# A change to a kernel

A Trainium2 kernel in Tile for eight cores. Each change is traced through the code before it is run; then its result is given, and at the end why.

## The inputs

From the reference program:

~~~python
kernel_name = 'mk_adj_resnorm_d4_adj_512_a15b75'
~~~

The reference program's inputs, by name, type and shape, before any split over the cores:

~~~text
x: bfloat16 [128, 128, 512]
adj: bfloat16 [128, 128]
L0_gnn_b: bfloat16 [128]
L1_gnn_Wq: bfloat16 [512, 512]
L1_gnn_bq: bfloat16 [512]
L1_gnn_Wk: bfloat16 [512, 512]
L1_gnn_bk: bfloat16 [512]
L1_gnn_Wv: bfloat16 [512, 512]
L1_gnn_bv: bfloat16 [512]
L1_gnn_Wo: bfloat16 [512, 512]
L1_gnn_bo: bfloat16 [512]
L2_gnn_W: bfloat16 [512, 512]
L2_gnn_a: bfloat16 [1024, 1]
L2_gnn_beta: bfloat16 [1]
L3_gnn_weight: bfloat16 [512, 512]
L3_gnn_bias: bfloat16 [512]
~~~

## The kernel

This version passes the check below.

~~~python
import functools
import heapq
from concourse import bass, mybir
from concourse.masks import make_identity
BF = mybir.dt.bfloat16
F32 = mybir.dt.float32
ACTF = mybir.ActivationFunctionType
ALU = mybir.AluOpType
AX = mybir.AxisListType
NB = 16
EPS = 1e-5
URGENCY = {
    "3b": 6564, "a": -18008, "ab": 7349, "am": -7876, "at": -1710, "av": 3366, "b1": 3633, "b2": 10417,
    "b3": -10668, "b4": -2325, "bc": 10871, "bd": -8441, "bm": -7919, "c1": -6611, "c2": 7546, "c3": -5544,
    "c4": -4375, "cbc": 13354, "cbt": -10181, "cf": -1758, "d2": -4476, "dg": -2985, "dr": 15572, "e": 1454,
    "e0": 4651, "e1": -35127, "em": -4254, "en": -8689, "ep": -15508, "f": 10609, "g0": 3154, "g1": -818,
    "gc": 12475, "gt": -7218, "h2": -10660, "h3": 15810, "h4": -12379, "i0": -4958, "i1": 866, "j2": -5060,
    "j4": -2894, "k": 21850, "k1": 3685, "k2": -7097, "k3": 12228, "k4": -7835, "k5": 5607, "kc": -11789,
    "m": -12639, "n0": -5881, "n1": -16096, "oc": -9607, "oc0": 4846, "oc1": 11760, "od": 4558, "om": 6832,
    "opn": -11253, "ot": -4094, "ot0": -20710, "ot1": 12020, "ou": 602, "p2": 31183, "pc": -1664, "pt": 12510,
    "q": -16440, "qc": -3969, "r2": 18154, "r3": 198, "r4": -4571, "rf": -3824, "s1": -5242, "s2": -9611,
    "sc": -18486, "sd": 3264, "sm": 1272, "snd": 10376, "sp": -38829, "t": -14633, "t0": 3594, "t1": -1534,
    "u": -7930, "v": 23766, "vc": 3224, "w": 22518, "wc0": -12445, "wc1": -3069, "wd": -3060, "wm": -2078,
    "wo": -8164, "wt0": 6154, "wt1": -3575, "x1": 12043, "x2": 26043, "x3": 6258, "xb": 22351, "xc": 7800,
    "xt": -17689, "y": -10014, "yc": 12627, "yt": -16539, "z3": -8210, "z4": -5392,
}
PACE = (1664, 8253, 14616, 43733, 24710, 9363, 18849, 12811, 11545, 28085, 25044, 43976, 47624, 92976, 92189, 83172)
GROUPS = ((0, 1), (1, 1), (2, 2), (4, 4), (8, 4), (12, 4))
GROUP = [(gi, b - s) for gi, (s, n) in enumerate(GROUPS) for b in range(s, s + n)]
ROUNDS = ((0, 5), (5, 5), (10, 6))
IN_DRAM = (4, 9, 10, 11)
def plan(NB, T, RES, jitter, pace, lat=200, same=130, M=262):
    ops = {}
    def op(n, e, d, deps=(), al=None, fr=None, rel=0, lag=()):
        ops[n] = dict(e=e, d=d, deps=list(deps), al=al, fr=fr, rel=rel, lag=dict(lag))
    def use(tile, b, n, writer, *readers):
        if b >= n:
            ops[writer, b]["deps"] += [(r, b - n) for r in readers]
    XA = (4200, 4600, 9000, 12500, 17500, 20500)
    WA = {"q": 6200, "k": 7900, "v": 10600, "w": 14100, "o": 15800, "g": 19000}
    op("cbt", "PE", 100, [], al="cb", rel=8300)
    op("cbc", "ACT", 450, ["cbt"], fr="cb")
    op("k1", "DVE", 470, rel=6000)
    op("k2", "POOL", 505, ["k1"])
    op("k3", "DVE", 360, ["k2"])
    op("k4", "PE", 450, ["k3"], al="C")
    op("k5", "DVE", 560, ["k4"], fr="C")
    for c in "wo":
        for h in "01":
            op(c + "t" + h, "PE", 2 * M, [], al="C" + c + h, rel=WA[c])
            op(c + "c" + h, "ACT", 910, [c + "t" + h], fr="C" + c + h)
        op(c + "m", "PE", 450, [c + "c0", c + "c1"] + (["wd" if c == "o" else "cbc"]), al="C" + c)
        op(c + "d", "DVE", 80, [c + "m"], fr="C" + c)
    op("bm", "PE", 4 * M, ["cbc"], al="Cb", rel=WA["o"])
    op("bd", "DVE", 610, ["bm"], fr="Cb")
    op("sm", "PE", 350, ["od"], al="Cs")
    op("sd", "DVE", 150, ["sm"], fr="Cs")
    for n in list(ops):
        ops[n, 0] = ops.pop(n)
        ops[n, 0]["deps"] = [(d, 0) for d in ops[n, 0]["deps"]]
    for k, (s, n) in enumerate(ROUNDS):
        op(("opn", k), "POOL", 150)
    for b in range(NB):
        gi, i = GROUP[b]
        gs, gn = GROUPS[gi]
        o = lambda n, e, d, deps=(), **k: op((n, b), e, d, [x if isinstance(x, tuple) else (x, b) for x in deps], **k)
        o("a", "PE", M, al="A", rel=XA[gi])
        o("am", "DVE", 600, ["a"], fr="A")
        o("b1", "DVE", 605, rel=XA[gi])
        o("c1", "DVE", 75, ["b1"])
        if i == gn - 1:
            bs = range(gs, gs + gn)
            o("cf", "DVE", 530, [(n, c) for n in ("am", "c1") for c in bs])
            o("rf", "POOL", 790, [("c1", c) for c in bs])
        o("x1", "DVE", 325, [("rf", gs + gn - 1), ("cf", gs + gn - 1)])
        o("xt", "PE", M, ["x1"], al="XT")
        o("xc", "ACT", 480, ["xt"], fr="XT")
        o("xb", "POOL", 1110, ["x1", ("bd", 0)])
        if i == gn - 1:
            dep = [("xc", c) for c in bs]
            for oc in range(4):
                for n in "qk":
                    op((n, gi, oc), "PE", gn * M, dep + [("cbc", 0)], al=n, rel=WA[n])
                    op((n + "c", gi, oc), "ACT", 150 + 107 * gn, [(n, gi, oc)], fr=n)
        o("v", "PE", 4 * M, ["xc"], al="V", rel=WA["v"])
        o("vc", "ACT", 480, ["v"], fr="V")
        o("sc", "PE", 3 * M, [(n, gi, oc) for n in ("qc", "kc") for oc in range(4)], al="S")
        o("t0", "DVE", 840, ["sc"])
        o("t1", "DVE", 840, ["t0"], fr="S")
        o("g0", "POOL", 1000, ["t0"])
        o("g1", "POOL", 1000, ["t1", "g0"])
        o("e0", "ACT", 525, ["g0"])
        o("e1", "ACT", 525, ["g1"])
        o("pt", "PE", 2 * M, ["e0", "e1"], al="PT")
        o("pc", "ACT", 910, ["pt"], fr="PT")
        o("av", "PE", 300, ["pc", "vc"], al="AV")
        o("i0", "DVE", 90, ["av"])
        o("i1", "DVE", 90, ["av"])
        o("n0", "DVE", 340, ["i0"])
        o("n1", "DVE", 340, ["i1", "n0"], fr="AV")
        o("ot", "PE", M, ["n0", "n1"], al="OT")
        o("oc", "ACT", 480, ["ot"], fr="OT")
        o("wo", "PE", 5 * M, ["oc", "xb"], al="Z2")
        o("sp", "PE", 250, ["oc", ("wd", 0), ("od", 0), ("sd", 0)], al="SP")
        o("b2", "DVE", 603, ["wo"])
        o("c2", "DVE", 75, ["b2"])
        o("h2", "DVE", 69, ["c2"])
        o("s2", "DVE", 135, ["c2", "sp"], fr="SP")
        o("r2", "POOL", 510, ["h2"])
        o("j2", "POOL", 235, ["r2"])
        o("x2", "ACT", 670, ["j2"], fr="Z2")
        o("dg", "DVE", 225, ["s2", "r2"])
        o("s1", "POOL", 235, ["s2", "r2"])
        o("ep", "PE", 70, ["dg"], al="EP")
        o("y", "ACT", 255, ["ep", "s1"], fr="EP")
        o("e", "DVE", 205, ["y"])
        o("em", "DVE", 215, ["e"])
        o("en", "DVE", 70, ["em"])
        o("p2", "ACT", 390, ["en"])
        o("dr", "DVE", 75, ["p2"])
        o("d2", "DVE", 165, ["dr"])
        o("at", "PE", 70, ["d2"], al="AT")
        o("ab", "DVE", 205, ["at", ("k5", 0)], fr="AT")
        o("gt", "PE", M, ["ab", "x2"], al="GT")
        o("gc", "ACT", 480, ["gt"], fr="GT")
        o("u", "PE", 4 * M, ["gc"], al="U")
        o("t", "ACT", 480, ["u"])
        o("m", "DVE", 605, ["u", "t"], fr="U")
        o("w", "DVE", 205, ["t"])
        o("z3", "POOL", 1110, ["m", "w"])
        o("b3", "DVE", 603, ["z3"])
        o("c3", "DVE", 75, ["b3"])
        o("h3", "DVE", 69, ["c3"])
        o("r3", "POOL", 510, ["h3"])
        o("x3", "DVE", 330, ["r3"])
        o("3b", "POOL", 1110, ["x3"])
        o("yt", "PE", M, ["x3", ("k5", 0)], al="YT")
        o("yc", "ACT", 480, ["yt"], fr="YT")
        o("z4", "PE", 5 * M, ["yc", "3b"], al="Z4")
        o("b4", "DVE", 603, ["z4"])
        o("c4", "DVE", 75, ["b4"])
        o("h4", "DVE", 69, ["c4"])
        o("r4", "POOL", 510, ["h4"])
        o("j4", "POOL", 235, ["r4"])
        o("f", "ACT", 670, ["j4"], fr="Z4")
        o("snd", "POOL", 150, ["f"])
        o("bc", "DMA", 2950, ["snd"], lag={("snd", b): 400})
        o("ou", "DMA", 6350 if b in IN_DRAM else 3200, ["bc"], lag={("bc", b): 1400})
        for n, w, *r in (
            (3, "t0", "g1", "e1"), (3, "e0", "pt"), (3, "pc", "av"), (3, "vc", "av"), (3, "n0", "ot"), (3, "oc", "wo", "sp"),
            (4, "xb", "wo"), (4, "x2", "m", "gt"), (4, "dg", "ep"), (4, "s1", "y"), (4, "y", "e"), (4, "e", "em"), (4, "em", "p2"), (4, "en", "p2"), (4, "dr", "d2"), (4, "p2", "at"), (4, "d2", "at"),
            (4, "ab", "gt"), (3, "gc", "u"), (3, "t", "z3"), (3, "m", "z3"), (3, "z3", "x3"), (3, "x3", "3b", "yt"),
            (3, "3b", "z4"), (3, "yc", "z4"), (4, "f", "snd"),
        ):
            use(None, b, n, w, *r)
    for k, (s, n) in enumerate(ROUNDS):
        for b in range(s, s + n):
            ops["snd", b]["deps"].append(("opn", k))
            ops["snd", b]["lag"]["opn", k] = 2500
            if b > s:
                ops["snd", b]["deps"].append(("snd", b - 1))
        if k:
            late = [("bc", s - 1)] + [("ou", b) for b in range(s) if b not in IN_DRAM]
            ops["opn", k]["deps"] += late
            ops["opn", k]["lag"] = {d: 2200 for d in late}
    width = {"S": 2, "AV": 2}
    succ = {n: [] for n in ops}
    for n, x in ops.items():
        for d in x["deps"]:
            succ[d].append(n)
    @functools.lru_cache(None)
    def rest(n):
        x = ops[n]
        if n[0] == "ou":
            return n[1] * T
        return min((rest(s) - (ops[s]["lag"].get(n) or (lat if ops[s]["e"] != x["e"] else same)) for s in succ[n]), default=10**9) - x["d"]
    pri = {n: rest(n) + jitter.get(n[0], 0) + pace[GROUPS[n[1]][0] if len(n) == 3 else n[1]] + k * 0.001 for k, n in enumerate(ops)}
    indeg = {n: len(x["deps"]) for n, x in ops.items()}
    ready = {e: {} for e in ("PE", "DVE", "ACT", "POOL", "DMA")}
    end = {}
    for n, x in ops.items():
        if not x["deps"]:
            ready[x["e"]][n] = x["rel"]
    free = {e: 0 for e in ready}
    banks, bankfree = 8, []
    out = []
    ev = [0] + sorted({x["rel"] for x in ops.values()})
    left = len(ops)
    while left:
        if not ev:
            return None
        t = heapq.heappop(ev)
        while ev and ev[0] == t:
            heapq.heappop(ev)
        for k in [k for k in bankfree if k[0] <= t]:
            banks += k[1]
            bankfree.remove(k)
        for e in ready:
            if free[e] > t:
                continue
            best = None
            for n, r in ready[e].items():
                if r > t:
                    continue
                x = ops[n]
                if x["al"]:
                    wd = width.get(x["al"], 1)
                    late = x["al"] in ("Z2", "SP", "EP", "AT", "GT", "U", "YT", "Z4", "OT", "AV", "PT")
                    if banks - wd < (0 if late else RES):
                        continue
                if best is None or pri[n] < pri[best]:
                    best = n
            if best is None:
                continue
            n = best
            x = ops[n]
            del ready[e][n]
            f = t + x["d"]
            free[e] = f
            end[n] = f
            out.append((t, n))
            left -= 1
            heapq.heappush(ev, f)
            if x["al"]:
                banks -= width.get(x["al"], 1)
            if x["fr"]:
                bankfree.append((f + lat, width.get(x["fr"], 1)))
                heapq.heappush(ev, f + lat)
            for s in succ[n]:
                indeg[s] -= 1
                if indeg[s] == 0:
                    y = ops[s]
                    r = max([y["rel"]] + [end[d] + (y["lag"].get(d) or (lat if ops[d]["e"] != y["e"] else same)) for d in y["deps"]])
                    ready[y["e"]][s] = r
                    heapq.heappush(ev, r)
    return max(end.values()), out, end
def input_shard_spec():
    return {"x": (("core_a", "core_b", "hbm"), None, None)}
def kernel(tc, ins, outs):
    nc = tc.nc
    out = outs[0]
    v, a, pe, g = nc.vector, nc.scalar, nc.tensor, nc.gpsimd
    x = ins["x"]
    with (
        tc.sbuf_pool(name="const", bufs=1) as cp,
        tc.sbuf_pool(name="work", bufs=4) as wp,
        tc.sbuf_pool(name="mid", bufs=3) as mp,
        tc.tile_pool(name="land", bufs=1, space=bass.MemoryType.DRAM) as lp,
        tc.psum_pool(name="ps", bufs=8) as pp,
    ):
        ov = out[:, :, :].rearrange("(r s) n f -> r s n f", r=8)
        def bank(shape, dt):
            return pp.tile(shape, dt, name="bank")
        b0 = cp.tile([128, 1], BF, name="b0")
        g.dma_start(out=b0[:], in_=ins["L0_gnn_b"][:].rearrange("(p o) -> p o", o=1))
        adjn = cp.tile([128, 128], BF, name="adjn")
        nc.sync.dma_start(out=adjn[:], in_=ins["adj"][:, :])
        colb = cp.tile([24, 128], BF, name="colb")
        for i, key in enumerate(("L1_gnn_bq", "L1_gnn_bk", "L1_gnn_bv", "L1_gnn_bo")):
            a.dma_start(out=colb[4 * i : 4 * i + 4, :], in_=ins[key][:].rearrange("(c p) -> c p", p=128))
        a.dma_start(out=colb[16:24, :], in_=ins["L2_gnn_a"][:, :].rearrange("(c p) o -> c (p o)", p=128))
        xall = cp.tile([128, NB, 512], BF, name="xall")
        W = {}
        for nm in "qkvowg":
            W[nm] = cp.tile([128, 4, 512], BF, name=f"W{nm}")
        def loadx(gi):
            s, n = GROUPS[gi]
            nc.sync.dma_start(out=xall[:, s : s + n, :], in_=x[s : s + n].rearrange("b n f -> n b f"))
        def loadw(nm, key):
            nc.sync.dma_start(out=W[nm][:], in_=ins[key][:, :].rearrange("(c p) f -> p c f", p=128))
        loadx(0)
        loadx(1)
        loadw("q", "L1_gnn_Wq")
        loadw("k", "L1_gnn_Wk")
        loadx(2)
        loadw("v", "L1_gnn_Wv")
        loadx(3)
        loadw("w", "L2_gnn_W")
        loadw("o", "L1_gnn_Wo")
        loadx(4)
        loadw("g", "L3_gnn_weight")
        loadx(5)
        ident = cp.tile([128, 128], BF, name="ident")
        make_identity(nc, ident[:])
        bo_bc = cp.tile([128, 512], BF, name="bo_bc")
        g.dma_start(out=bo_bc[:], in_=ins["L1_gnn_bo"][:].partition_broadcast(128))
        b3_bc = cp.tile([128, 512], BF, name="b3_bc")
        g.dma_start(out=b3_bc[:], in_=ins["L3_gnn_bias"][:].partition_broadcast(128))
        beta = cp.tile([128, 1], BF, name="beta")
        g.dma_start(out=beta[:], in_=ins["L2_gnn_beta"][:].partition_broadcast(128))
        ones = cp.tile([128, 128], BF, name="ones")
        v.memset(ones[:], 1.0)
        mhalf = cp.tile([128, NB], F32, name="mhalf")
        v.memset(mhalf[:], -0.5)
        vbs = [cp.tile([128, 8, 65], BF, name=f"vb{i}") for i in range(3)]
        for vb in vbs:
            v.memset(vb[:, :, 64:65], 1.0)
        adjT = cp.tile([128, 128], BF, name="adjT")
        pt = bank([128, 8, 128], BF)
        pe.transpose(pt[:, 0, :], adjn[:], ident[:])
        v.tensor_copy(adjT[:], pt[:, 0, :])
        adjf = cp.tile([128, 128], F32, name="adjf")
        g.tensor_copy(adjf[:], adjn[:])
        mask = cp.tile([128, 128], F32, name="mask")
        g.tensor_scalar(mask[:], adjf[:], -1.0, 1.0, ALU.mult, ALU.add)
        g.tensor_scalar(mask[:], mask[:], -1e9, None, ALU.mult)
        identf = cp.tile([128, 128], F32, name="identf")
        g.tensor_copy(identf[:], ident[:])
        b0f = cp.tile([128, 1], F32, name="b0f")
        v.tensor_copy(b0f[:], b0[:])
        cb = cp.tile([128, 24], F32, name="cb")
        cbb = cp.tile([128, 24], BF, name="cbb")
        bq8 = cp.tile([128, 4], F32, name="bq8")
        acol = cp.tile([128, 4, 2], BF, name="acol")
        dram = [lp.tile([8, 128, 512], BF, name=f"land{i}", addr_space="Local") for i in range(len(IN_DRAM))]
        sbuf = [cp.tile([128, 8, 512], BF, name=f"every{i}") for i in range(4)]
        at_hand = [b for b in range(NB) if b not in IN_DRAM]
        def land(b):
            if b in IN_DRAM:
                return dram[IN_DRAM.index(b)][:]
            return sbuf[at_hand.index(b) % 4][:]
        mv1 = cp.tile([128, NB, 2], F32, name="mv1")
        amax = cp.tile([128, NB], F32, name="amax")
        c1 = cp.tile([128, NB], F32, name="c1")
        rs1 = cp.tile([128, NB], F32, name="rs1")
        xT = [cp.tile([128, 4, n, 128], BF, name=f"xT{i}") for i, (_, n) in enumerate(GROUPS)]
        qTs = [cp.tile([128, 4, n * 128], BF, name=f"qT{i}") for i, (_, n) in enumerate(GROUPS)]
        kTs = [cp.tile([128, 4, n * 128], BF, name=f"kT{i}") for i, (_, n) in enumerate(GROUPS)]
        D = [dict() for _ in range(NB)]
        K = {}
        def w(d, name, shape, dt=BF, pool=wp):
            d[name] = pool.tile(shape, dt, name=name)
            return d[name]
        def f_a(b):
            D[b]["A"] = bank([128, 512], F32)
            pe.matmul(D[b]["A"][:], lhsT=adjT[:], rhs=xall[:, b, :], start=True, stop=True)
        def f_am(b):
            v.reduce_max(amax[:, b : b + 1], D[b]["A"][:], AX.X)
        def f_b1(b):
            v.bn_stats(w(D[b], "st1", [128, 6], F32)[:], xall[:, b, :])
        def f_c1(b):
            v.bn_aggr(mv1[:, b, :], D[b]["st1"][:])
        def f_cf(b):
            s = GROUPS[GROUP[b][0]][0]
            bs = slice(s, b + 1)
            r0 = wp.tile([128, 4], F32, name="r0")
            r0 = r0[:, 0 : b + 1 - s]
            v.tensor_scalar(r0, amax[:, bs], b0f[:, 0:1], 0.0, ALU.add, ALU.max)
            m1 = wp.tile([128, 4], F32, name="m1")
            m1 = m1[:, 0 : b + 1 - s]
            v.tensor_tensor(m1, mv1[:, bs, 0], r0, ALU.add)
            v.tensor_tensor(c1[:, bs], m1, r0, ALU.subtract)
        def f_rf(b):
            s = GROUPS[GROUP[b][0]][0]
            bs = slice(s, b + 1)
            g.tensor_scalar(rs1[:, bs], mv1[:, bs, 1], EPS, None, ALU.add)
            g.tensor_tensor(rs1[:, bs], rs1[:, bs], mhalf[:, 0 : b + 1 - s], ALU.pow)
        def f_x1(b):
            v.tensor_scalar(xall[:, b, :], xall[:, b, :], c1[:, b : b + 1], rs1[:, b : b + 1], ALU.subtract, ALU.mult)
        def f_xt(b):
            pt = D[b]["xt"] = bank([128, 8, 128], BF)
            for c in range(4):
                pe.transpose(pt[:, c, :], xall[:, b, c * 128 : c * 128 + 128], ident[:])
        def f_xc(b):
            gi, i = GROUP[b]
            a.copy(xT[gi][:, :, i, :], D[b]["xt"][:, 0:4, :])
        def f_xb(b):
            g.tensor_tensor(w(D[b], "x1b", [128, 512])[:], xall[:, b, :], boe[:], ALU.add)
        def f_q(gi, oc):
            ps = K["q", gi, oc] = bank([128, GROUPS[gi][1] * 128], F32)
            for c in range(4):
                pe.matmul(ps[:], lhsT=W["q"][:, c, oc * 128 : oc * 128 + 128], rhs=xT[gi][:, c, :, :], start=(c == 0), stop=(c == 3))
        def f_qc(gi, oc):
            a.activation(qTs[gi][:, oc, :], K["q", gi, oc][:], ACTF.Identity, bias=bq8[:, oc : oc + 1], scale=0.125)
        def f_k(gi, oc):
            ps = K["k", gi, oc] = bank([128, GROUPS[gi][1] * 128], F32)
            for c in range(4):
                pe.matmul(ps[:], lhsT=W["k"][:, c, oc * 128 : oc * 128 + 128], rhs=xT[gi][:, c, :, :], start=(c == 0), stop=(c == 3))
        def f_kc(gi, oc):
            a.activation(kTs[gi][:, oc, :], K["k", gi, oc][:], ACTF.Identity, bias=cb[:, 4 + oc : 5 + oc], scale=1.0)
        def f_v(b):
            ps = D[b]["pv"] = bank([128, 512], F32)
            gi, i = GROUP[b]
            for c in range(4):
                pe.matmul(ps[:], lhsT=xT[gi][:, c, i, :], rhs=W["v"][:, c, :], start=(c == 0), stop=(c == 3))
        def f_vc(b):
            a.copy(vbs[b % 3][:, :, 0:64], D[b]["pv"][:].rearrange("p (h e) -> p h e", h=8))
        def f_sc(b):
            d = D[b]
            gi, i = GROUP[b]
            qT, kT = qTs[gi], kTs[gi]
            ns = slice(i * 128, i * 128 + 128)
            d["S"] = [bank([128, 4, 128], F32) for _ in range(2)]
            for hp in range(4):
                for hf in range(2):
                    pr = slice(hf * 64, hf * 64 + 64)
                    pe.matmul(d["S"][hf][:, hp, :], lhsT=qT[pr, hp, ns], rhs=kT[pr, hp, ns], start=True, stop=True)
            w(d, "nmx", [128, 2, 4], F32)
            w(d, "Sm", [128, 2, 4, 128], F32, mp)
            w(d, "P", [128, 2, 4, 128], BF, mp)
        def f_t(b, hf):
            d = D[b]
            for hp in range(4):
                v.tensor_tensor_reduce(d["Sm"][:, hf, hp, :], d["S"][hf][:, hp, :], mask[:], -1.0, 3.0e38, ALU.add, ALU.min, d["nmx"][:, hf, hp : hp + 1])
        def f_g(b, hf):
            d = D[b]
            g.tensor_tensor(d["Sm"][:, hf], d["nmx"][:, hf].unsqueeze(2).to_broadcast([128, 4, 128]), d["Sm"][:, hf], ALU.subtract)
        def f_e(b, hf):
            d = D[b]
            a.activation(d["P"][:, hf], d["Sm"][:, hf], ACTF.Exp)
        def f_pt(b):
            d = D[b]
            d["pt"] = bank([128, 8, 128], BF)
            for hf in range(2):
                for hp in range(4):
                    pe.transpose(d["pt"][:, hf * 4 + hp, :], d["P"][:, hf, hp, :], ident[:])
        def f_pc(b):
            d = D[b]
            a.copy(w(d, "PT", [128, 8, 128], BF, mp)[:], d["pt"][:])
        def f_av(b):
            d = D[b]
            d["po"] = [bank([128, 4, 65], F32) for _ in range(2)]
            for hf in range(2):
                for hp in range(4):
                    pe.matmul(d["po"][hf][:, hp, :], lhsT=d["PT"][:, hf * 4 + hp, :], rhs=vbs[b % 3][:, 2 * hp + hf, :], start=True, stop=True)
            w(d, "o", [128, 4, 2, 64], BF, mp)
        def f_i(b, hf):
            d = D[b]
            v.reciprocal(w(d, f"rsum{hf}", [128, 4, 1], F32)[:], d["po"][hf][:, :, 64:65])
        def f_n(b, hf):
            d = D[b]
            v.tensor_tensor(d["o"][:, :, hf, :], d["po"][hf][:, :, 0:64], d[f"rsum{hf}"][:].to_broadcast([128, 4, 64]), ALU.mult)
        def f_ot(b):
            d = D[b]
            d["ot"] = bank([128, 8, 128], BF)
            for c in range(4):
                pe.transpose(d["ot"][:, c, :], d["o"][:, c].rearrange("p h e -> p (h e)"), ident[:])
        def f_oc(b):
            d = D[b]
            a.copy(w(d, "oT", [128, 4, 128], BF, mp)[:], d["ot"][:, 0:4, :])
        def f_wo(b):
            d = D[b]
            z = d["z2"] = bank([128, 512], F32)
            for c in range(4):
                pe.matmul(z[:], lhsT=d["oT"][:, c, :], rhs=W["o"][:, c, :], start=(c == 0), stop=False)
            pe.matmul(z[:], lhsT=ident[:], rhs=d["x1b"][:], start=False, stop=True)
        def f_sp(b):
            d = D[b]
            gi, i = GROUP[b]
            sp = d["sp"] = bank([128, 2], F32)
            for c in range(4):
                pe.matmul(sp[:], lhsT=d["oT"][:, c, :], rhs=wowab[:, c, :], start=(c == 0), stop=False)
            for c in range(4):
                pe.matmul(sp[:], lhsT=xT[gi][:, c, i, :], rhs=wab[:, c, :], start=False, stop=False)
            pe.matmul(sp[:], lhsT=ones[:], rhs=csab[:], start=False, stop=True)
        def f_b(b, i):
            d = D[b]
            v.bn_stats(w(d, f"st{i}", [128, 6], F32)[:], d[{2: "z2", 3: "z3", 4: "z4"}[i]][:])
        def f_c(b, i):
            d = D[b]
            v.bn_aggr(w(d, f"mv{i}", [128, 2], F32)[:], d[f"st{i}"][:])
        def f_h(b, i):
            d = D[b]
            v.tensor_scalar(w(d, f"ve{i}", [128, 1], F32)[:], d[f"mv{i}"][:, 1:2], EPS, None, ALU.add)
        def f_r(b, i):
            d = D[b]
            g.tensor_tensor(w(d, f"rs{i}", [128, 1], F32)[:], d[f"ve{i}"][:], mhalf[:, 0:1], ALU.pow)
        def f_j(b, i):
            d = D[b]
            g.tensor_scalar(w(d, f"nm{i}", [128, 1], F32)[:], d[f"mv{i}"][:, 0:1], d[f"rs{i}"][:, 0:1], -1.0, ALU.mult, ALU.mult)
        def f_s2(b):
            d = D[b]
            v.scalar_tensor_tensor(w(d, "s2", [128, 2], F32)[:], nswa[:], d["mv2"][:, 0:1], d["sp"][:], ALU.mult, ALU.add)
        def f_x2(b):
            d = D[b]
            a.activation(w(d, "x2", [128, 512])[:], d["z2"][:], ACTF.Identity, bias=d["nm2"][:, 0:1], scale=d["rs2"][:, 0:1])
        def f_dg(b):
            d = D[b]
            v.tensor_scalar(w(d, "dg", [128, 128])[:], ident[:], d["s2"][:, 1:2], d["rs2"][:, 0:1], ALU.mult, ALU.mult)
        def f_s1(b):
            d = D[b]
            g.tensor_tensor(w(d, "s1", [128, 1], F32)[:], d["s2"][:, 0:1], d["rs2"][:, 0:1], ALU.mult)
        def f_ep(b):
            d = D[b]
            d["ep"] = bank([128, 128], F32)
            pe.matmul(d["ep"][:], lhsT=ones[:], rhs=d["dg"][:], start=True, stop=True)
        def f_y(b):
            d = D[b]
            a.activation(w(d, "y", [128, 128], F32)[:], d["ep"][:], ACTF.Identity, bias=d["s1"][:, 0:1], scale=1.0)
        def f_ee(b):
            d = D[b]
            e = w(d, "e", [128, 128], F32)
            v.scalar_tensor_tensor(e[:], d["y"][:], 0.2, d["y"][:], ALU.mult, ALU.max)
        def f_em(b):
            d = D[b]
            w(d, "em", [128, 128], F32)
            w(d, "mx2", [128, 1], F32)
            v.tensor_tensor_reduce(d["em"][:], d["e"][:], adjf[:], 1.0, -3.0e38, ALU.mult, ALU.max, d["mx2"][:])
        def f_en(b):
            d = D[b]
            v.tensor_scalar(w(d, "nx2", [128, 1], F32)[:], d["mx2"][:], -1.0, None, ALU.mult)
        def f_p2(b):
            d = D[b]
            a.activation(w(d, "P2", [128, 128])[:], d["em"][:], ACTF.Exp, bias=d["nx2"][:, 0:1], scale=1.0, accum_out=w(d, "sm2", [128, 1], F32)[:])
        def f_dr(b):
            d = D[b]
            v.reciprocal(w(d, "rc2", [128, 1], F32)[:], d["sm2"][:])
        def f_d2(b):
            d = D[b]
            v.tensor_scalar(w(d, "dg2", [128, 128])[:], ident[:], d["rc2"][:, 0:1], None, ALU.mult)
        def f_at(b):
            d = D[b]
            d["at"] = bank([128, 128], F32)
            pe.matmul(d["at"][:], lhsT=d["P2"][:], rhs=d["dg2"][:], start=True, stop=True)
        def f_ab(b):
            d = D[b]
            v.tensor_tensor(w(d, "attB", [128, 128])[:], d["at"][:], identb[:], ALU.add)
        def f_gt(b):
            d = D[b]
            d["gt"] = bank([128, 4, 128], F32)
            for c in range(4):
                pe.matmul(d["gt"][:, c, :], lhsT=d["x2"][:, c * 128 : c * 128 + 128], rhs=d["attB"][:], start=True, stop=True)
        def f_gc(b):
            d = D[b]
            a.copy(w(d, "gT", [128, 4, 128], BF, mp)[:], d["gt"][:])
        def f_u(b):
            d = D[b]
            d["u"] = bank([128, 512], F32)
            for c in range(4):
                pe.matmul(d["u"][:], lhsT=d["gT"][:, c, :], rhs=W["w"][:, c, :], start=(c == 0), stop=(c == 3))
        def f_tt(b):
            d = D[b]
            a.activation(w(d, "t", [128, 512], BF, mp)[:], d["u"][:], ACTF.Exp)
        def f_m(b):
            d = D[b]
            v.scalar_tensor_tensor(w(d, "m", [128, 512], BF, mp)[:], d["u"][:], 0.0, d["x2"][:], ALU.max, ALU.add)
        def f_w(b):
            d = D[b]
            v.tensor_scalar(d["t"][:], d["t"][:], 1.0, -1.0, ALU.min, ALU.add)
        def f_z3(b):
            d = D[b]
            g.tensor_tensor(w(d, "z3", [128, 512], BF, mp)[:], d["t"][:], d["m"][:], ALU.add)
        def f_x3(b):
            d = D[b]
            v.tensor_scalar(w(d, "x3", [128, 512], BF, mp)[:], d["z3"][:], d["mv3"][:, 0:1], d["rs3"][:, 0:1], ALU.subtract, ALU.mult)
        def f_3b(b):
            d = D[b]
            g.tensor_tensor(w(d, "x3b", [128, 512], BF, mp)[:], d["x3"][:], b3_bc[:], ALU.add)
        def f_yt(b):
            d = D[b]
            d["yt"] = bank([128, 4, 128], F32)
            for c in range(4):
                pe.matmul(d["yt"][:, c, :], lhsT=d["x3"][:, c * 128 : c * 128 + 128], rhs=nadjT[:], start=True, stop=True)
        def f_yc(b):
            d = D[b]
            a.copy(w(d, "yT", [128, 4, 128], BF, mp)[:], d["yt"][:])
        def f_z4(b):
            d = D[b]
            z = d["z4"] = bank([128, 512], F32)
            for c in range(4):
                pe.matmul(z[:], lhsT=d["yT"][:, c, :], rhs=W["g"][:, c, :], start=(c == 0), stop=False)
            pe.matmul(z[:], lhsT=ident[:], rhs=d["x3b"][:], start=False, stop=True)
        def f_f(b):
            d = D[b]
            a.activation(w(d, "fin", [128, 512])[:], d["z4"][:], ACTF.Identity, bias=d["nm4"][:, 0:1], scale=d["rs4"][:, 0:1])
        def f_opn(k):
            if k:
                K["cm"].__exit__(None, None, None)
            s, n = ROUNDS[k]
            K["cm"] = tc.collective(replica_groups=[list(range(8))], shared_outs=[land(b) for b in range(s, s + n)], sems=n)
            K["cc"] = K["cm"].__enter__(), s
        def f_snd(b):
            cc, s = K["cc"]
            dst = land(b)
            spread = dst.rearrange("r p f -> p r f") if b in IN_DRAM else dst
            inc = cc.remote_dma_broadcast_einops(spread, D[b]["fin"][:], remote_sem=cc.sems[b - s], repeat="R p f -> S p R f")
            cc.wait_inc(cc.sems[b - s], inc, acquire=[dst])
            nc.sync.dma_start(out=ov[:, b] if b in IN_DRAM else ov[:, b].rearrange("r n f -> n r f"), in_=dst)
            D[b].clear()
        def half(f, hf):
            return lambda b: f(b, hf)
        CHAIN = {
            "xb": f_xb, "v": f_v, "vc": f_vc, "sc": f_sc, "t0": half(f_t, 0), "t1": half(f_t, 1),
            "g0": half(f_g, 0), "g1": half(f_g, 1), "e0": half(f_e, 0), "e1": half(f_e, 1),
            "pt": f_pt, "pc": f_pc, "av": f_av, "i0": half(f_i, 0), "n0": half(f_n, 0), "i1": half(f_i, 1), "n1": half(f_n, 1), "ot": f_ot, "oc": f_oc,
            "wo": f_wo, "sp": f_sp, "s2": f_s2, "x2": f_x2, "dg": f_dg, "s1": f_s1, "ep": f_ep,
            "y": f_y, "e": f_ee, "em": f_em, "en": f_en, "dr": f_dr, "p2": f_p2, "d2": f_d2, "at": f_at, "ab": f_ab, "gt": f_gt, "gc": f_gc,
            "u": f_u, "t": f_tt, "m": f_m, "w": f_w, "z3": f_z3, "x3": f_x3, "3b": f_3b,
            "yt": f_yt, "yc": f_yc, "z4": f_z4, "f": f_f, "snd": f_snd,
        }
        for i in (2, 3, 4):
            for n, f in (("b", f_b), ("c", f_c), ("h", f_h), ("r", f_r), ("j", f_j)):
                CHAIN[f"{n}{i}"] = half(f, i)
        LN1 = {"a": f_a, "am": f_am, "b1": f_b1, "c1": f_c1}
        X1 = {"x1": f_x1, "xt": f_xt, "xc": f_xc}
        QK = {"q": f_q, "qc": f_qc, "k": f_k, "kc": f_kc}
        wab = cp.tile([128, 4, 2], BF, name="wab")
        wowab = cp.tile([128, 4, 2], BF, name="wowab")
        boe = cp.tile([128, 512], BF, name="boe")
        csab = cp.tile([128, 2], BF, name="csab")
        nswa = cp.tile([128, 2], F32, name="nswa")
        deg = cp.tile([128, 1], F32, name="deg")
        dpos = cp.tile([128, 1], F32, name="dpos")
        dinv = cp.tile([128, 1], F32, name="dinv")
        adjd = wp.tile([128, 128], F32, name="y")
        nadjT = cp.tile([128, 128], BF, name="nadjT")
        betaf = cp.tile([128, 1], F32, name="betaf")
        identb = cp.tile([128, 128], F32, name="identb")
        def f_wt(nm, hf):
            if ("WT", nm) not in K:
                K["WT", nm] = mp.tile([128, 4, 4, 128], BF, name="Sm")
            pt = K["wt", nm, hf] = bank([128, 8, 128], BF)
            for k in range(8):
                c, fc = divmod(hf * 8 + k, 4)
                pe.transpose(pt[:, k, :], W[nm][:, c, fc * 128 : fc * 128 + 128], ident[:])
        def f_wc(nm, hf):
            a.copy(K["WT", nm][:, 2 * hf : 2 * hf + 2], K["wt", nm, hf][:].rearrange("p (c f) n -> p c f n", c=2))
        def f_wm(nm, src):
            sp = K["wm", nm] = bank([128, 8], F32)
            for c in range(4):
                for fc in range(4):
                    pe.matmul(sp[:, 2 * c : 2 * c + 2], lhsT=K["WT", nm][:, c, fc, :], rhs=src[:, fc, :], start=(fc == 0), stop=(fc == 3))
        def f_wd(nm, dst):
            v.tensor_copy(dst[:], K["wm", nm][:].rearrange("p (c k) -> p c k", k=2))
        def f_bm():
            ps = K["bm"] = bank([128, 512], F32)
            for c in range(4):
                pe.matmul(ps[:], lhsT=cbb[:, 8 + c : 9 + c].to_broadcast([128, 128]), rhs=W["o"][:, c, :], start=(c == 0), stop=(c == 3))
        def f_bd():
            v.tensor_tensor(boe[:], K["bm"][:], bo_bc[:], ALU.add)
        def f_sm():
            sp = K["sm"] = bank([128, 4], F32)
            for c in range(4):
                pe.matmul(sp[:, 0:2], lhsT=cbb[:, 8 + c : 9 + c].to_broadcast([128, 128]), rhs=wowab[:, c, :], start=(c == 0), stop=False)
            for c in range(4):
                pe.matmul(sp[:, 0:2], lhsT=cbb[:, 12 + c : 13 + c].to_broadcast([128, 128]), rhs=wab[:, c, :], start=False, stop=(c == 3))
            for c in range(4):
                pe.matmul(sp[:, 2:4], lhsT=ones[:], rhs=wab[:, c, :], start=(c == 0), stop=(c == 3))
        def f_sd():
            v.tensor_scalar(csab[:], K["sm"][:, 0:2], 1.0 / 128, None, ALU.mult)
            v.tensor_scalar(nswa[:], K["sm"][:, 2:4], -1.0, None, ALU.mult)
        def f_cbt():
            K["cb"] = bank([128, 24], BF)
            pe.transpose(K["cb"][:], colb[:], ident[0:24, 0:24])
        def f_cbc():
            a.copy(cb[:], K["cb"][:])
            a.copy(cbb[:], K["cb"][:])
            a.mul(bq8[:], K["cb"][:, 0:4], 0.125)
            a.copy(acol[:], K["cb"][:, 16:24].rearrange("p (k c) -> p c k", k=2))
        def f_k1():
            v.reduce_sum(deg[:], adjf[:], AX.X)
            v.tensor_scalar(dpos[:], deg[:], 0.0, None, ALU.is_gt)
            v.tensor_scalar(dinv[:], deg[:], 1e-37, None, ALU.max)
        def f_k2():
            g.tensor_tensor(dinv[:], dinv[:], mhalf[:, 0:1], ALU.pow)
        def f_k3():
            v.tensor_tensor(dinv[:], dinv[:], dpos[:], ALU.mult)
            v.tensor_scalar(adjd[:], adjf[:], dinv[:, 0:1], None, ALU.mult)
        def f_k4():
            K["k4"] = bank([128, 128], F32)
            pe.transpose(K["k4"][:], adjd[:], identf[:])
        def f_k5():
            v.tensor_scalar(nadjT[:], K["k4"][:], dinv[:, 0:1], None, ALU.mult)
            v.tensor_copy(betaf[:], beta[:])
            v.tensor_scalar(identb[:], identf[:], betaf[:, 0:1], None, ALU.mult)
        OPS = {**CHAIN, **LN1, **X1, **QK, "cf": f_cf, "rf": f_rf, "opn": f_opn}
        for n, f in {"k1": f_k1, "k2": f_k2, "k3": f_k3, "k4": f_k4, "k5": f_k5, "cbt": f_cbt, "cbc": f_cbc, "bm": f_bm, "bd": f_bd, "sm": f_sm, "sd": f_sd}.items():
            OPS[n] = lambda _, f=f: f()
        for nm, src, dst in (("w", acol, wab), ("o", wab, wowab)):
            for hf in range(2):
                OPS[f"{nm}t{hf}"] = lambda _, nm=nm, hf=hf: f_wt(nm, hf)
                OPS[f"{nm}c{hf}"] = lambda _, nm=nm, hf=hf: f_wc(nm, hf)
            OPS[nm + "m"] = lambda _, nm=nm, src=src: f_wm(nm, src)
            OPS[nm + "d"] = lambda _, nm=nm, dst=dst: f_wd(nm, dst)
        _, steps, _ = plan(NB, 10250, 0, URGENCY, PACE)
        with tc.manual_schedule(engines={mybir.EngineType.PE, mybir.EngineType.DVE, mybir.EngineType.Activation, mybir.EngineType.Pool}):
            for _, (n, *args) in steps:
                if n in OPS:
                    OPS[n](*args)
        K["cm"].__exit__(None, None, None)
~~~

## The check

Each version is built for the chip and then run in the instruction-level simulator with its race detector on. The run must end, and the outputs must be finite and agree with the reference within bounds. A version can fail by a data race, a semaphore race, a deadlock, NaN or inf, wrong values, a read of memory that it has not written, or a refusal by the build. The simulator fills memory that was never written with NaN and refuses most reads of bytes that still belong to an earlier tile. Tile gives a tile its slot at its first write; tiles of one tag take their slots in the order in which the code first writes them, while other ready work may be reordered; a deadlock over slots is found when the kernel is built.

## Change 1, to the kernel above

~~~diff
--- before.py
+++ after.py
@@ -1,6 +1,7 @@
 import functools
 import heapq
 from concourse import bass, mybir
+from concourse.libnrt import PhysicalAddress, get_dma_mask_from_physical, logical_to_physical_core_id
 from concourse.masks import make_identity
 BF = mybir.dt.bfloat16
 F32 = mybir.dt.float32
@@ -10,25 +11,25 @@
 NB = 16
 EPS = 1e-5
 URGENCY = {
-    "3b": 6564, "a": -18008, "ab": 7349, "am": -7876, "at": -1710, "av": 3366, "b1": 3633, "b2": 10417,
-    "b3": -10668, "b4": -2325, "bc": 10871, "bd": -8441, "bm": -7919, "c1": -6611, "c2": 7546, "c3": -5544,
-    "c4": -4375, "cbc": 13354, "cbt": -10181, "cf": -1758, "d2": -4476, "dg": -2985, "dr": 15572, "e": 1454,
-    "e0": 4651, "e1": -35127, "em": -4254, "en": -8689, "ep": -15508, "f": 10609, "g0": 3154, "g1": -818,
-    "gc": 12475, "gt": -7218, "h2": -10660, "h3": 15810, "h4": -12379, "i0": -4958, "i1": 866, "j2": -5060,
-    "j4": -2894, "k": 21850, "k1": 3685, "k2": -7097, "k3": 12228, "k4": -7835, "k5": 5607, "kc": -11789,
-    "m": -12639, "n0": -5881, "n1": -16096, "oc": -9607, "oc0": 4846, "oc1": 11760, "od": 4558, "om": 6832,
-    "opn": -11253, "ot": -4094, "ot0": -20710, "ot1": 12020, "ou": 602, "p2": 31183, "pc": -1664, "pt": 12510,
-    "q": -16440, "qc": -3969, "r2": 18154, "r3": 198, "r4": -4571, "rf": -3824, "s1": -5242, "s2": -9611,
-    "sc": -18486, "sd": 3264, "sm": 1272, "snd": 10376, "sp": -38829, "t": -14633, "t0": 3594, "t1": -1534,
-    "u": -7930, "v": 23766, "vc": 3224, "w": 22518, "wc0": -12445, "wc1": -3069, "wd": -3060, "wm": -2078,
-    "wo": -8164, "wt0": 6154, "wt1": -3575, "x1": 12043, "x2": 26043, "x3": 6258, "xb": 22351, "xc": 7800,
-    "xt": -17689, "y": -10014, "yc": 12627, "yt": -16539, "z3": -8210, "z4": -5392,
+    "3b": -21715, "a": -46179, "ab": 4991, "am": -2760, "at": -5961, "av": -37677, "b1": 15707, "b2": -5346,
+    "b3": -12728, "b4": -13177, "bc": -2675, "bd": -2610, "bm": -13092, "c1": 6801, "c2": -6808, "c3": 16612,
+    "c4": 6930, "cbc": 2292, "cbt": -8035, "cf": -558, "d2": -12270, "dg": 6409, "dr": 19884, "e": 3982,
+    "e0": -10984, "e1": -21393, "em": 12789, "en": -2676, "ep": 5680, "f": 10882, "g0": -12337, "g1": -7584,
+    "gc": -2269, "gt": -45611, "h2": 18259, "h3": -19651, "h4": -3852, "i0": 5371, "i1": -11750, "j2": -15724,
+    "j4": -13305, "k": 3116, "k1": -3197, "k2": -11611, "k3": -10610, "k4": -4838, "k5": 1113, "kc": 17186,
+    "m": 24267, "n0": -4778, "n1": -12097, "oc": -4072, "oc0": 9003, "oc1": -18846, "od": 1982, "om": 4667,
+    "opn": -2952, "ot": -11404, "ot0": -6934, "ot1": -11051, "ou": 5705, "p2": -22272, "pc": 10018, "pt": 2934,
+    "q": -16040, "qc": -272, "r2": -2919, "r3": -14281, "r4": -7661, "rf": -342, "s1": 2101, "s2": 2024,
+    "sc": 9715, "sd": 12301, "sm": 42314, "snd": 10461, "sp": -7863, "t": -3894, "t0": 64, "t1": -17660,
+    "u": 9393, "v": 26615, "vc": 4978, "w": 15509, "wc0": -8177, "wc1": -10716, "wd": 11778, "wm": 4851,
+    "wo": -33223, "wt0": -12418, "wt1": 6676, "x1": -15511, "x2": 9763, "x3": -14694, "xb": 9715, "xc": -4562,
+    "xt": -18592, "y": -2537, "yc": -13602, "yt": -3875, "z3": -20738, "z4": 16797,
 }
-PACE = (1664, 8253, 14616, 43733, 24710, 9363, 18849, 12811, 11545, 28085, 25044, 43976, 47624, 92976, 92189, 83172)
+PACE = (12091, 24595, 14712, 58586, 56993, 41464, 67743, 54038, 57703, 40613, 75890, 93016, 97791, 110125, 123832, 129677)
 GROUPS = ((0, 1), (1, 1), (2, 2), (4, 4), (8, 4), (12, 4))
 GROUP = [(gi, b - s) for gi, (s, n) in enumerate(GROUPS) for b in range(s, s + n)]
-ROUNDS = ((0, 5), (5, 5), (10, 6))
-IN_DRAM = (4, 9, 10, 11)
+ROUNDS = ((0, 16),)
+IN_DRAM = tuple(range(12))
 def plan(NB, T, RES, jitter, pace, lat=200, same=130, M=262):
     ops = {}
     def op(n, e, d, deps=(), al=None, fr=None, rel=0, lag=()):
@@ -144,7 +145,7 @@
         o("j4", "POOL", 235, ["r4"])
         o("f", "ACT", 670, ["j4"], fr="Z4")
         o("snd", "POOL", 150, ["f"])
-        o("bc", "DMA", 2950, ["snd"], lag={("snd", b): 400})
+        o("bc", "NET", 1500, ["snd"], lag={("snd", b): 400})
         o("ou", "DMA", 6350 if b in IN_DRAM else 3200, ["bc"], lag={("bc", b): 1400})
         for n, w, *r in (
             (3, "t0", "g1", "e1"), (3, "e0", "pt"), (3, "pc", "av"), (3, "vc", "av"), (3, "n0", "ot"), (3, "oc", "wo", "sp"),
@@ -176,7 +177,7 @@
         return min((rest(s) - (ops[s]["lag"].get(n) or (lat if ops[s]["e"] != x["e"] else same)) for s in succ[n]), default=10**9) - x["d"]
     pri = {n: rest(n) + jitter.get(n[0], 0) + pace[GROUPS[n[1]][0] if len(n) == 3 else n[1]] + k * 0.001 for k, n in enumerate(ops)}
     indeg = {n: len(x["deps"]) for n, x in ops.items()}
-    ready = {e: {} for e in ("PE", "DVE", "ACT", "POOL", "DMA")}
+    ready = {e: {} for e in ("PE", "DVE", "ACT", "POOL", "DMA", "NET")}
     end = {}
     for n, x in ops.items():
         if not x["deps"]:
@@ -571,11 +572,28 @@
             K["cc"] = K["cm"].__enter__(), s
         def f_snd(b):
             cc, s = K["cc"]
-            dst = land(b)
-            spread = dst.rearrange("r p f -> p r f") if b in IN_DRAM else dst
-            inc = cc.remote_dma_broadcast_einops(spread, D[b]["fin"][:], remote_sem=cc.sems[b - s], repeat="R p f -> S p R f")
-            cc.wait_inc(cc.sems[b - s], inc, acquire=[dst])
-            nc.sync.dma_start(out=ov[:, b] if b in IN_DRAM else ov[:, b].rearrange("r n f -> n r f"), in_=dst)
+            dst, fin, sem = land(b), D[b]["fin"], cc.sems[b - s]
+            for arm in tc.SwitchCoreId([mybir.EngineType.Pool], n=256):
+                rank = arm.logical % 8
+                first = arm.logical - rank
+                phys = [logical_to_physical_core_id(first + r, arm.node_id_4) for r in range(8)]
+                masks = [get_dma_mask_from_physical(p, phys[0]) for p in phys]
+                if rank:
+                    to = PhysicalAddress.from_phys(phys[0], node_id=arm.node_id_4)
+                    cc.remote_dma(
+                        dst[rank] if b in IN_DRAM else dst[:, rank, :],
+                        fin[:],
+                        remote_sem=sem,
+                        pid=to.pnc,
+                        routing_id=to.rid,
+                        dma_engine_mask=masks[rank],
+                    )
+                else:
+                    if b == s:
+                        cc.wait_entry_barrier(synchronizes=[dst])
+                    cc.wait_inc(sem, sum(m.bit_count() for m in masks[1:]), acquire=[dst])
+            nc.sync.dma_start(out=ov[0, b], in_=fin[:])
+            nc.sync.dma_start(out=ov[1:8, b] if b in IN_DRAM else ov[1:8, b].rearrange("r n f -> n r f"), in_=dst[1:8] if b in IN_DRAM else dst[:, 1:8, :])
             D[b].clear()
         def half(f, hf):
             return lambda b: f(b, hf)
@@ -672,7 +690,7 @@
                 OPS[f"{nm}c{hf}"] = lambda _, nm=nm, hf=hf: f_wc(nm, hf)
             OPS[nm + "m"] = lambda _, nm=nm, src=src: f_wm(nm, src)
             OPS[nm + "d"] = lambda _, nm=nm, dst=dst: f_wd(nm, dst)
-        _, steps, _ = plan(NB, 10250, 0, URGENCY, PACE)
+        _, steps, _ = plan(NB, 7500, 0, URGENCY, PACE)
         with tc.manual_schedule(engines={mybir.EngineType.PE, mybir.EngineType.DVE, mybir.EngineType.Activation, mybir.EngineType.Pool}):
             for _, (n, *args) in steps:
                 if n in OPS:
~~~

### Trace

1. The hunks, in order.
 - An import of `PhysicalAddress`, `get_dma_mask_from_physical` and `logical_to_physical_core_id`.
 - New `URGENCY` and `PACE` numbers: only the order of issue changes.
 - `ROUNDS = ((0, 16),)`: one collective, 16 landing buffers, 16 semaphores. `IN_DRAM = tuple(range(12))`: twelve DRAM tiles `land0..11`, with b = 12..15 in SBUF `every0..3`.
 - In `plan`, `bc` moves to a queue "NET" with duration 1500, and `ready` gains that key.
 - `f_snd`: the broadcast becomes a gather into rank 0 through a per-core switch on Pool, followed by two output DMAs.
 - `plan` is called with T = 7500.

2. Can `plan` still finish with "NET"? `free = {e: 0 for e in ready}` takes its keys from `ready`, so "NET" exists in both. `bc` has no `al`, so no bank is involved. `opn` has only k = 0, and `if k:` skips the `late` list, so no cycle through `opn` appears. For b = 0 `snd` depends on `f` and `opn`; for b = 1..15 it also depends on `snd` b-1. This chain has no loop.

3. Do the landing indices fit? `at_hand` is [12, 13, 14, 15], so `land(12)` is `sbuf[0]` and `land(15)` is `sbuf[3]`; each is used once. `land(0)` is `dram[0]`, `land(7)` is `dram[7]` and `land(11)` is `dram[11]`. All sixteen are distinct, so dropping the close and reopen between rounds loses no reuse guard. Before, `at_hand` held twelve items over four SBUF tiles and needed those rounds. SBUF still holds four `every` tiles of 8 KiB, so there is no growth there. DRAM gains eight tiles of 1 MiB.

4. Are the semaphores indexed in range? s = 0, so `cc.sems[b - s]` runs 0, 7, 15 of `sems=n` = 16. Each sample has its own semaphore and each is waited on once, so increments of sample 7 cannot satisfy the wait of sample 6. The Trainium skill's DMA page asks for one semaphore per in-flight slot, and this arrangement gives it.

5. Does the awaited count equal what arrives? For rank r the sender passes `dma_engine_mask=masks[rank]`, where `masks[r]` comes from `get_dma_mask_from_physical(p, phys[0])`. The root waits for `sum(m.bit_count() for m in masks[1:])`, which is seven senders with the same masks. Rank 0 neither sends nor is counted. If each selected engine posts one increment, the two sides agree. The builder's increment per engine is not printed.

6. Could a sender write before the root is inside the collective? The root calls `cc.wait_entry_barrier(synchronizes=[dst])` at b = 0, and no later trip repeats it. Senders have only `cc.remote_dma`, whose own entry wait is not printed. The root's landing buffers have no earlier access to their bytes: apart from `f_opn`, which only names them in `shared_outs`, `f_snd` alone touches `land(b)`, once per b. A remote write therefore has no earlier read or write of those bytes on the root to race with.

7. Is the root's read ordered after the remote writes? `cc.wait_inc(..., acquire=[dst])` stands before the `nc.sync.dma_start` that reads `dst`, and `acquire` is what connects the wait on Pool with the read on SP. The root reads only `dst[1:8]`, or `dst[:, 1:8, :]` when in SBUF. Slot 0 is never written, but it is never read either, because `ov[0, b]` comes from `fin`.

8. Shapes. `dst[rank]` is [128, 512] in DRAM; `dst[:, rank, :]` is [128, 512] in SBUF; `fin` is [128, 512] BF. `ov[0, b]` is [128, 512]. `ov[1:8, b]` and `dst[1:8]` are both [7, 128, 512]. The SBUF form is [128, 7, 512] on both sides, with partitions in dim 0, as the skill's SBUF rule wants. The dtype is unchanged and the queue is SP with a plain copy, so the HWDGE limits are kept. The outer size 7 restricts the engine count, which costs only time.

9. `fin` has four slots. Its readers are now the remote DMA in an arm and the local `ov[0, b]` copy. Both name `fin[:]`, so the slot's release depends on both. At b = 4 `f` writes slot 0 after the b = 0 readers; `plan` has `(4, "f", "snd")`, which puts `snd` 0 ahead of `f` 4 in issue order.

10. What do ranks 1..7 write? They take the `if rank` arm, send, and have no `cc.wait_inc` there. Then they copy `fin` to `ov[0, b]`, and `dst[1:8]` to the rest. No one writes `dst` on those cores: every send goes to `phys[0]`. Their `out` is therefore wrong in every row block, with unwritten landing bytes in blocks 1..7. If each core's output were compared, this would be NaN or an unwritten read on the first sample. The printed lines do not say whose `out` is compared. Writing the core's own `fin` at row 0 is meaningful only on rank 0, so the version stakes everything on rank 0's copy being the result. This remains open.

11. Can the new order deadlock over slots? PSUM uses one tag with eight slots; `plan` keeps `banks` and refuses an allocation when `banks - wd` is below zero, with `S` and `AV` taking two. Issue order therefore follows a feasible run. For the work tags, `use` ties each write to readers three or four samples back. Two extra tiles escape it. `f_wt` takes tag "Sm" for "w" and "o" in a pool of three, and `adjd` takes tag "y" among four. The tile "WT o" is freed by `om`, which needs `wd` on DVE; a `t0` issued earlier on DVE while waiting for that slot would close a cycle. `wd` follows `wm`, with release at 14100 for "w" and 15800 for "o", while `sc` must first pass the q and k stages of its group. The exact order with the new `URGENCY` cannot be worked out by hand. No cycle was found.

12. The arithmetic is untouched: no compute helper differs, and all true dependencies are Tile's. `em`, `p2` and the rest keep their lines. The Pool switch adds branches on Pool only.

13. Weighing. The riskiest new access is the read of `dst[1:8]`. On rank 0, `cc.wait_inc(sem, ..., acquire=[dst])` closes it. On ranks 1..7 nothing does, which matters only if those cores' outputs or reads are judged. The second risk is a slot cycle through "Sm". Rank 0's result is complete and ordered by the printed lines, so a narrow pass is forecast, with an unwritten read or NaN on the other ranks as the main alternative.

Verdict before the run: it passes the check (chance of passing: 53 in 100).

### Result

The version produced NaN or inf.

~~~text
concourse.bass_interp.WorkerFailure: Worker process crashed during simulation: 4 (exit code 1), 5 (exit code 1), 6 (exit code 1), 7 (exit code 1)
Worker 4 raised bass_rust.NonfiniteError: land0_175 has 458752 nan elements, 100%
(The other workers' errors are in this exception's `raised`, and on stderr.)
~~~

## Trying a fix

Step 10 found this. Workers 4 to 7 raise it, and worker 4 names `land0_175`: 458752 is 7 × 128 × 512, exactly `dst[1:8]` for b = 0. The copy after the join runs on every core, though only rank 0 receives; it belongs in rank 0's arm, behind `cc.wait_inc`.

~~~diff
--- before.py
+++ after.py
@@ -593,6 +593,6 @@
                         cc.wait_entry_barrier(synchronizes=[dst])
                     cc.wait_inc(sem, sum(m.bit_count() for m in masks[1:]), acquire=[dst])
+                    g.dma_start(out=ov[1:8, b] if b in IN_DRAM else ov[1:8, b].rearrange("r n f -> n r f"), in_=dst[1:8] if b in IN_DRAM else dst[:, 1:8, :])
             nc.sync.dma_start(out=ov[0, b], in_=fin[:])
-            nc.sync.dma_start(out=ov[1:8, b] if b in IN_DRAM else ov[1:8, b].rearrange("r n f -> n r f"), in_=dst[1:8] if b in IN_DRAM else dst[:, 1:8, :])
             D[b].clear()
         def half(f, hf):
~~~

Only rank 0 now reads landing bytes, behind its arm's count. The copy is issued from Pool because the switch covers Pool alone. Rank 0's Pool may wait there for the senders, but they need nothing from its later work, so no cycle follows. The open risks are the unprinted increment per engine, hidden so far by the NaN, and whether the outputs of ranks 1 to 7, unwritten in blocks 1 to 7, are compared. A pass is somewhat likelier than not. Chance of passing: 57 in 100.

The patched version passed the check.

The pass bears out that the landing read belonged in rank 0's arm, and that blocks 1 to 7 of the other ranks are not judged; the patched version was not run on a chip. "Workers 4 to 7 raise it" says too much: all four crashed, but the printed error is worker 4's. The patch cures the fault.

## Why change 1 failed

The rule is the check's own: memory never written holds NaN, and most reads of it, this copy's included, are a failure by themselves, whether or not the result is compared. On ranks 1 to 7 the copy after the join waits for the root's total, but the join pads their count up to it, so the copy goes ahead although no data has arrived. Before the change the broadcast filled `dst` on all eight cores, and `wait_inc` with `acquire=[dst]` stood outside any arm. On a chip the stray copy would move leftover bytes into rows that nobody compares (not run).

The trace in hindsight. Step 10 reached the place and even named NaN on the first sample. It made the failure depend on "If each core's output were compared" and left it open, and step 13 repeated that it "matters only if those cores' outputs or reads are judged". The check as printed lists a read of unwritten memory as a failure of its own, so the copy after the join was already enough, with no output comparison needed.

Step 7 speaks of a "wait on Pool"; by default `wait_inc` executes nothing there, and the later accesses of `dst` wait. Step 8's engine limit of 7 concerns the DRAM form alone; the SBUF form has 128 outermost.

The second suspicion, a slot cycle through "Sm" in step 11, is not borne out: the patched version keeps the same `URGENCY`, `PACE` and `plan`, and it was built and passed. Step 11's "Two extra tiles escape it" also undercounts: its own lines name three (two under "Sm", one under "y"), and small tags such as `rs2` have no entry in the `use` list either. The increment per engine that step 5 left open agrees with the awaited count, as far as the pass shows.

To carry over. When a broadcast to every core becomes a gather to one, check each read of the landing buffer that stands outside the receiving core's arm: the other cores issue it too, on bytes that nothing there has written.
